# A change to a kernel

A Trainium2 kernel in raw Bass. Each change is traced through the code before it is run; then its result is given, and at the end why.

## The inputs

The reference program's inputs, by name, type and shape:

~~~text
L0_attn_a_u: float32 [16, 256, 128]
L0_attn_a_A_log: float32 [64]
L0_attn_a_D: float32 [128]
L0_attn_a_C_re: float32 [128, 64]
L0_attn_a_C_im: float32 [128, 64]
L0_attn_a_log_dt: float32 [128]
L0_attn_b_W_attn: float32 [768, 128]
L0_attn_b_W_proj: float32 [128, 512]
L0_ffn_Wg: float32 [128, 8]
L0_ffn_bg: float32 [8]
L0_ffn_W1: float32 [8, 128, 256]
L0_ffn_b1: float32 [8, 256]
L0_ffn_W2: float32 [8, 256, 128]
L0_ffn_b2: float32 [8, 128]
~~~

## The kernel

This version passes the check below. Parts that the changes do not touch are left out, as marked.

~~~python
import math
from contextlib import ExitStack
from dataclasses import dataclass
import numpy as np
import concourse.bass as bass
from concourse import mybir
F32 = mybir.dt.float32
F16 = mybir.dt.float16
U32 = mybir.dt.uint32
I32 = mybir.dt.int32
ALU = mybir.AluOpType
ACT = mybir.ActivationFunctionType
AX_X = mybir.AxisListType.X
P = 128
BATCH, SEQ, D = 16, 256, 128
HALVES = SEQ // P
TILES = BATCH * HALVES
STATES = 64
EXPERTS, HIDDEN = 8, 256
HBLK = HIDDEN // P
HEADS, SETS = 16, 4
HD = D // HEADS
# ... lines 23 to 28 stand in the diff
FFN_TILES = 4
FFN_CHUNKS = TILES // FFN_TILES
CH = FFN_TILES * P
QUADS, LANES = 4, 4
SLOT = 32
SCALE = 1.0 / math.sqrt(HD)
PAIRS = SETS // 2
TILE = 3 * BANK
BOTH = None
STEPS_Q = (((0, 0, 0), (1, 0, 0), (2, 1, BOTH)),
# ... lines 39 to 42 left out
STEPS_B = 4 * QUADS
PROBS = 7
KEYS, SWAPPED = SETS, SETS + 1
RDEN_MIN, RDEN_MAX = 1e-15, 1e25
MASKED = -1e38
WSCALE = 64.0
W_MIN, W_MAX, B1_MAX = 2.0 ** -3, 2.0 ** 7, 2.0 ** 13
B2_SCALE = 4.0
COMB = FFN_TILES * EXPERTS
COMB_ROWS = 3 * COMB
# ... lines 53 to 59 stand in the diff
    f = np.arange(SEQ)
    ang = 2.0 * np.pi * np.outer(f, n) / FREQ
    cos, sin = np.cos(ang), -np.sin(ang)
    nyq = np.cos(np.pi * n)
    sin_packed = sin.copy()
    sin_packed[0] = nyq
    forward = np.concatenate([cos, sin_packed])
    cos_last = cos[:P].copy()
    cos_last[0] = nyq
    taps = np.concatenate([cos, sin, cos_last])
    weight = np.full((SEQ, 1), 2.0 / FREQ)
    weight[0] = 1.0 / FREQ
    inverse = np.concatenate([weight * cos, np.concatenate([nyq[None] / FREQ, (weight * sin)[1:]])])
    def by_sample(m):
        return np.ascontiguousarray(m.T.reshape(HALVES, P, m.shape[0]).transpose(1, 0, 2)).astype(np.float32)
    inv = np.ascontiguousarray(inverse.reshape(4, P, SEQ).transpose(1, 0, 2)).astype(np.float32)
    return by_sample(forward), by_sample(taps), inv
def shape_constants():
    forward, taps, inverse = dft_constants()
    k = np.arange(P)[:, None]
    return {
# ... lines 81 to 87 stand in the diff
        "c_expert": np.tile(np.arange(EXPERTS, dtype=np.float32), (P, FFN_TILES, 1)),
    }
def build(nc, dr, out):
    with ExitStack() as ctx:
        build_in(nc, dr, out, ctx)
def build_in(nc, dr, out, ctx):
    def sb(name, shape, dt=F32, of=ctx):
        return of.enter_context(nc.sbuf_tensor(name, shape, dt))
    def sem(name):
        return ctx.enter_context(nc.semaphore(name))
    psum = ctx.enter_context(nc.psum_tensor("psum", [P, 8 * BANK], F32))
    def bank(n):
        return psum[:, n * BANK:(n + 1) * BANK]
    stream = sb("stream", [P, TILES, D])
    mixed = sb("mixed", [P, TILES, D])
    good = sb("good", [P, 2])
    bad = sb("bad", [1, 1], I32)
    bad_weights, bad_scores = sb("bad_weights", [1, 1]), sb("bad_scores", [1, 1])
    widest = sb("widest", [P, 2 * EXPERTS])
    extent = sb("extent", [P, 4])
    extents = sb("extents", [1, 4])
    within = sb("within", [1, 4])
    normed = sb("normed", [P, TILES, D])
    stats = sb("stats", [P, TILES, 6])
    meanvar = sb("meanvar", [P, TILES, 2])
    rstd = sb("rstd", [P, TILES])
# ... lines 114 to 120 stand in the diff
    bg = sb("bg", [P, EXPERTS])
    w1 = sb("w1_parts", [P, 2, EXPERTS, HIDDEN], F16)
    b1 = sb("b1", [P, EXPERTS * HBLK + EXPERTS])
    w2 = sb("w2_parts", [P, 2, EXPERTS * HBLK, D], F16)
    b2, b2_parts = sb("b2", [EXPERTS, D]), sb("b2_parts", [COMB_ROWS, CH], F16)
    eye_half = sb("eye_half", [P, P], F16)
    wqkv = sb("wqkv", [P, (SETS + 2) * D])
    wqkv_parts = sb("wqkv_parts", [P, 2, SETS + 2, D], F16)
    wproj = sb("wproj", [P, SETS, D])
    xt, xt_parts = sb("xt", [P, 2, CH]), sb("xt_parts", [P, 2, 2, CH], F16)
    logits, top = sb("logits", [P, 2, FFN_TILES, EXPERTS]), sb("top", [P, 2, FFN_TILES, 8])
    top_at, top_no = sb("top_at", [P, 2, FFN_TILES, 8], U32), sb("top_no", [P, 2, FFN_TILES, 2])
    gap, wpair = sb("gap", [P, 2, FFN_TILES]), sb("wpair", [P, 2, 2, FFN_TILES])
    pick = sb("pick", [P, 2, 2, FFN_TILES, EXPERTS])
    comb, comb_y = sb("comb", [P, 2, FFN_TILES, EXPERTS]), sb("comb_y", [P, 2, FFN_TILES, EXPERTS])
# ... lines 136 to 153 stand in the diff
        yhat = sb("yhat", [P, 2, 4, BANK], of=own)
    with ExitStack() as own:
        at_x = sb("at_x", [P, 2, 2, SEQ], F16, of=own)
        parts = sb("parts", [P, 2, 2, SETS + 2, SEQ], F16, of=own)
        qstack = sb("qstack", [P, 2, QUADS, SETS, SEQ], F16, of=own)
        kstack = sb("kstack", [P, 2, QUADS, SEQ], F16, of=own)
        vstack = sb("vstack", [P, 2, HALVES, 2 * HD + HEADS * SLOT], of=own)
        with ExitStack() as inner:
            sb("prob_first_steps", [P, 2, TILE], of=inner)
            hidden_first = sb("hidden_first", [P, HRING, HBLK, CH], of=inner)
# ... lines 164 to 172 left out
    with ExitStack() as own:
        hidden_whole = sb("hidden_whole", [P, HRING, HBLK, CH], of=own)
        gen_w1 = sb("gen_w1", [P, EXPERTS, HIDDEN], of=own)
        gen_w2 = sb("gen_w2", [P, EXPERTS * HBLK, D], of=own)
    with ExitStack() as own:
        gen_xt = sb("gen_xt", [P, SEQ], of=own)
        gen_qk = sb("gen_qk", [P, SETS + 1, SEQ], of=own)
        gen_v = sb("gen_v", [P, HALVES, D], of=own)
# ... lines 181 to 188 left out
        o_h = sb("gen_out", [P, SETS * HALVES, HD], of=own)
        gen_tok, gen_rows = sb("gen_out_tokens", [P, SETS * D], of=own), sb("gen_out_rows", [P, SETS * P], of=own)
    BH = BATCH * HEADS
    kept_x = nc.dram_tensor("kept_x", [P, TILES, D], F32, kind="Internal").ap()
    scratch = nc.dram_tensor("qk_parts", [2, ROWS, QUADS, SETS + 2, SEQ], F16, kind="Internal").ap()
    dq = nc.dram_tensor("gen_q", [BH, SETS, HD, SEQ], F32, kind="Internal").ap()
    dk = nc.dram_tensor("gen_k", [BH, HD, SEQ], F32, kind="Internal").ap()
    dv = nc.dram_tensor("gen_v_rows", [BH, SEQ, HD], F32, kind="Internal").ap()
    do = nc.dram_tensor("gen_o", [BH, SETS, SEQ, HD], F32, kind="Internal").ap()
    x_tiles = dr["L0_attn_a_u"].rearrange("b (h p) m -> p (b h) m", p=P)
# ... lines 199 to 210 stand in the diff
        agg: object
        eps: object
        rstd: object
        out: object
    def new_norm(tag):
# ... lines 216 to 224 stand in the diff
        "transformed", "multiplied", "combined", "inverted", "conv_out"))
    xt_up, xt_copied, xt_high, xt_low, logit_up, routed, gap_exp = (sem(n) for n in (
        "xt_up", "xt_copied", "xt_high", "xt_low", "logits_up", "routed", "gap_exp"))
    combt_up, combt_copied, base_up, based = (sem(n) for n in ("comb_t_up", "comb_t_copied", "base_up", "based"))
    hid_up, relued, low_first, low_second, down_up, accum = (sem(n) for n in (
        "hidden_up", "relued", "low_first_half", "low_second_half", "down_up", "accumulated"))
    STEPS = 14
    STACK = 2 * 2 * LANES * 16
    ranged, range_up, counted, count_up, judged = (sem(n) for n in (
        "weight_ranged", "weight_range_up", "counted", "count_up", "judged"))
    zeroed, at_up, at_high, at_low, qkv_up, hi_done, lo_done, v_up, v_copied = (sem(n) for n in (
        "v_zeroed", "at_x_up", "at_x_high", "at_x_low", "qkv_up", "qk_high", "qk_low", "v_up", "v_copied"))
    s_parts = [sem(f"parts_stored{i}") for i in range(2)]
    s_stack = [sem(f"stack_landed{i}") for i in range(2)]
    scored, exped, masked, weighed = (sem(n) for n in (
        "scored", "exped", "masked", "weighed"))
    turned, inverted_den, o_normed, rows_up, in_count, projected, attn_done = (sem(n) for n in (
        "out_turned", "den_inverted", "out_normed", "rows_turned", "range_counted", "projected", "attn_done"))
    g_stream, g_weights = sem("gen_stream_landed"), sem("gen_weights_landed")
    g_pe, g_act, g_dve, g_dma = (sem(n) for n in ("gen_tensor", "gen_scalar", "gen_vector", "gen_dma"))
    l_in, l_p, l_v, l_t, l_a, l_out = (sem(n) for n in (
# ... lines 246 to 269 left out
    def gpsimd_norm_rstd(e, norm, i, t0, n):
        e.wait_ge(norm.agg, i + 1)
        e.tensor_scalar(vareps[:, t0:t0 + n], meanvar[:, t0:t0 + n, 1], EPS, None, ALU.add).then_inc(norm.eps, 1)
# ... lines 273 to 275 left out
    def vector_norm_tiles(e, norm, i, x, t0, n):
        e.wait_ge(norm.rstd, i + 1)
        for t in range(t0, t0 + n):
            last = e.tensor_scalar(normed[:, t, :], x[:, t, :], meanvar[:, t, 0:1], rstd[:, t:t + 1],
                                   ALU.subtract, ALU.mult)
        return last
    def vector_norm_out(e, norm, i, x, t0, n):
        vector_norm_tiles(e, norm, i, x, t0, n).then_inc(norm.out, 1)
    def vector_conv_stats(e, ch):
        e.wait_ge(s_x[ch], 16)
        vector_norm_stats(e, conv_norm, ch, stream, ch * CONV_TILES, CONV_TILES)
    def vector_conv_normed(e, ch):
        vector_norm_out(e, conv_norm, ch, stream, ch * CONV_TILES, CONV_TILES)
    def gpsimd_conv_rstd(e, ch):
        gpsimd_norm_rstd(e, conv_norm, ch, ch * CONV_TILES, CONV_TILES)
    def sync_loads(e):
# ... lines 292 to 312 stand in the diff
         .then_inc(s_expw, 16)
        e.dma_start(expert_no[:], dr["c_expert"]).then_inc(s_expw, 16)
        e.dma_start(b1[:], dr["b1_cols"]).then_inc(s_expw, 16)
        e.dma_start(b2[:], dr["L0_ffn_b2"]).then_inc(s_expw, 16)
        e.dma_start(b2_whole[:], dr["b2_blocks"]).then_inc(s_expw, 16)
        e.dma_start(wqkv[:], dr["w_attn_cols"]).then_inc(s_attw, 16)
        e.dma_start(wproj[:], dr["w_proj_rows"]).then_inc(s_attw, 16)
    def sync_keep(e):
        for ch in range(CONV_CHUNKS):
# ... lines 322 to 398 stand in the diff
            for flat, cut in ((w1_flat, w1), (w2_flat, w2), (qkv_flat, wqkv_parts))]
    def scalar_cut_weights(e):
        for i, (whole, landed) in enumerate(((w1_flat, s_w1), (w2_flat, s_w2))):
            e.wait_ge(landed, 16)
            e.mul(whole, whole, WSCALE).then_inc(scaled, 1)
            e.wait_ge(scaled, i + 1)
            e.copy(CUTS[i][1][0], whole).then_inc(high_cut, 1)
        e.wait_ge(s_attw, ATTW)
        e.mul(qkv_flat, wqkv[:], WSCALE).then_inc(scaled, 1)
        e.wait_ge(scaled, 3)
        e.copy(CUTS[2][1][0], qkv_flat).then_inc(high_cut, 1)
        e.wait_ge(s_expw, EXPW)
        e.mul(b2_parts[:], b2_whole[:], B2_SCALE).then_inc(b2_high, 1)
    def vector_cut_biases(e):
        low = slice(COMB, 2 * COMB)
        e.tensor_copy(eye_half[:], eye[:])
        e.wait_ge(b2_high, 1)
        e.scalar_tensor_tensor(out=b2_parts[low, :], in0=b2_whole[low, :], scalar=B2_SCALE, in1=b2_parts[low, :],
                               op0=ALU.mult, op1=ALU.subtract).then_inc(b2_cut, 1)
    def gpsimd_low_weights(e, n):
        for i, (flat, (high, low)) in enumerate(CUTS):
            share = flat.shape[1] // CONV_CHUNKS
            cols = slice(n * share, (n + 1) * share)
# ... lines 422 to 425 left out
    def tensor_forward(e, ch, pos):
        un = normed[:, ch * CONV_TILES:(ch + 1) * CONV_TILES, :].rearrange("p (b h) m -> p h b m", h=HALVES)
        i = FORWARD_ORDER[pos]
        if pos == 0:
            e.wait_ge(s_forward, 16)
            e.wait_ge(conv_norm.out, ch + 1)
        if ch:
            e.wait_ge(multiplied, 8 * (ch - 1) + 4 * (pos // 2) + 3 + pos % 2)
        for h in range(HALVES):
            last = e.matmul(bank(pos), forward[:, h, i * P:(i + 1) * P], un[:, h], start=(h == 0),
                            stop=(h == HALVES - 1))
        last.then_inc(transformed, 1)
    def vector_products(e, ch):
        for f in range(2):
            re, im = bank(2 * f), bank(2 * f + 1)
# ... lines 441 to 444 left out
            for n, (src, k) in enumerate(((re, f), (im, 2 + f), (re, 2 + f), (im, last_cos))):
                e.tensor_tensor(prod[:, f, n, :].rearrange("p (b m) -> p b m", m=D),
                                src.rearrange("p (b m) -> p b m", m=D),
                                khat[:, k:k + 1, :].to_broadcast([P, CONV_BATCHES, D]), ALU.mult)\
                 .then_inc(multiplied, 1)
    def gpsimd_combine(e, ch):
        s = ch % 2
        if ch >= 2:
            e.wait_ge(inverted, HALVES * (ch - 1))
        for f in range(2):
            e.wait_ge(multiplied, 8 * ch + 4 * f + 2)
            e.tensor_tensor(yhat[:, s, f, :], prod[:, f, 0, :], prod[:, f, 1, :], ALU.subtract).then_inc(combined, 1)
# ... lines 457 to 462 stand in the diff
                e.wait_ge(conv_out, HALVES * (ch - 1) + h + 1)
            for i in range(4):
                last = e.matmul(bank(4 + h), inverse[:, i, h * P:(h + 1) * P], yhat[:, ch % 2, i, :], start=(i == 0),
                                stop=(i == 3))
            last.then_inc(inverted, 1)
    def vector_residual(e, ch):
        for h in range(HALVES):
            e.wait_ge(inverted, HALVES * ch + h + 1)
            half = stream[:, ch * CONV_TILES:(ch + 1) * CONV_TILES, :].rearrange("p (b h) m -> p h b m", h=HALVES)[:, h]
            e.tensor_tensor(half, bank(4 + h).rearrange("p (b m) -> p b m", m=D), half, ALU.add).then_inc(conv_out, 1)
    def bias_bank(m, ch):
        return bank(6) if m is second and ch == 0 else bank(7)
# ... lines 475 to 491 left out
    def tensor_xt(e, m, ch):
# ... lines 493 to 496 left out
        for i in range(FFN_TILES):
            last = e.transpose(bank(6)[:, i * P:(i + 1) * P], normed[:, ch * FFN_TILES + i, :], eye[:])
        last.then_inc(xt_up, 1)
    def scalar_xt(e, m, ch):
# ... lines 501 to 504 left out
        e.copy(xt[:, s, :], bank(6)).then_inc(xt_copied, 1)
        if not m.whole:
            e.copy(xt_parts[:, s, 0, :], bank(6)).then_inc(xt_high, 1)
# ... lines 508 to 522 left out
    def vector_top(e, m, ch):
        n, s = m.at + ch, ch % 2
        e.wait_ge(logit_up, n + 1)
        e.tensor_tensor(logits[:, s], bias_bank(m, ch)[:, 0:FFN_TILES * EXPERTS].rearrange("p (t e) -> p t e", e=EXPERTS),
                        bg[:].rearrange("p (a e) -> p a e", a=1).to_broadcast([P, FFN_TILES, EXPERTS]), ALU.add)\
# ... lines 528 to 537 left out
    def scalar_gap(e, m, ch):
        n, s = m.at + ch, ch % 2
        e.wait_ge(routed, STEPS * n + 4)
        e.activation(gap[:, s, :], gap[:, s, :], ACT.Exp).then_inc(gap_exp, 1)
    def vector_pick(e, m, ch):
# ... lines 543 to 547 left out
        e.tensor_scalar(wpair[:, s, 1, :], gap[:, s, :], 1.0, None, ALU.add).then_inc(routed, 1)
# ... lines 549 to 551 left out
        e.tensor_tensor(wpair[:, s, 1, :], wpair[:, s, 0, :], gap[:, s, :], ALU.mult).then_inc(routed, 1)
        for k in range(2):
            last = e.tensor_tensor(pick[:, s, k], expert_no[:],
                                   top_no[:, s, :, k:k + 1].to_broadcast([P, FFN_TILES, EXPERTS]), ALU.is_equal)
        last.then_inc(routed, 1)
    def vector_comb(e, m, ch):
# ... lines 558 to 560 left out
        for k in range(2):
            last = e.tensor_tensor(pick[:, s, k], pick[:, s, k],
                                   wpair[:, s, k, :].rearrange("p (t a) -> p t a", a=1).to_broadcast(
                                       [P, FFN_TILES, EXPERTS]), ALU.mult)
# ... lines 565 to 568 left out
        e.tensor_tensor(comb[:, s], pick[:, s, 0], pick[:, s, 1], ALU.add).then_inc(routed, 1)
        whole = comb[:, s].rearrange("p t x -> p (t x)")
        e.wait_ge(routed, at + 11)
        e.tensor_copy(comb_parts[:, s, 0:2, :], whole.rearrange("p (a c) -> p a c", a=1).to_broadcast([P, 2, COMB]))\
         .then_inc(routed, 1)
        e.tensor_scalar(comb_y[:, s], comb[:, s], 1.0 if m.whole else 1.0 / WSCALE, None, ALU.mult).then_inc(routed, 1)
# ... lines 575 to 579 left out
    def tensor_comb_t(e, m, ch):
# ... lines 581 to 583 left out
        if m.whole:
            for i in range(FFN_TILES):
                last = e.transpose(bank(6)[0:EXPERTS, i * P:(i + 1) * P], comb[:, s, i, :], eye[:])
        else:
            e.wait_ge(xt_high, n + 1)
            last = e.matmul(bank(6)[0:COMB_ROWS, 0:P], comb_parts[:, s].rearrange("p k c -> p (k c)"), eye_half[:],
                            start=True, stop=True)
        last.then_inc(combt_up, 1)
    def scalar_comb_t(e, m, ch):
# ... lines 593 to 596 left out
        if m.whole:
            e.copy(comb_t[:, s, :], bank(6)[0:EXPERTS, :]).then_inc(combt_copied, 1)
        else:
            e.copy(comb_rows[:, s, :], bank(6)[0:COMB_ROWS, 0:P]).then_inc(combt_copied, 1)
# ... lines 601 to 611 left out
    def vector_base(e, m, ch):
# ... lines 613 to 615 left out
        e.scalar_tensor_tensor(out=m.y[:, t0:t0 + FFN_TILES, :], in0=bias_bank(m, ch).rearrange("p (t m) -> p t m", m=D),
                               scalar=1.0 if m.whole else 1.0 / B2_SCALE, in1=m.x[:, t0:t0 + FFN_TILES, :],
                               op0=ALU.mult, op1=ALU.add).then_inc(based, 1)
    def tensor_up(e, m, ch, ex):
# ... lines 620 to 623 left out
        for k in range(HBLK):
# ... lines 625 to 627 left out
            cols = slice(k * P, (k + 1) * P)
            if m.whole:
                e.matmul(bank(u % 4), m.w1[:, ex, cols], xt[:, s, :], start=True, stop=True).then_inc(hid_up, 1)
            else:
                for n, (w_part, x_part) in enumerate(PRODUCTS):
                    last = e.matmul(bank(u % 4), m.w1[:, w_part, ex, cols], xt_parts[:, s, x_part, :],
                                    start=(n == 0), stop=(n == len(PRODUCTS) - 1))
                last.then_inc(hid_up, 1)
    def scalar_relu(e, m, ch, ex):
        i = (m.at + ch) * EXPERTS + ex
        r = i % HRING
        scale = 1.0 if m.whole else 1.0 / WSCALE
        for k in range(HBLK):
# ... lines 641 to 645 left out
            last = e.activation(m.hidden[:, r, k, :], bank(u % 4), ACT.Relu, scale=scale, bias=bias)
            if not m.whole:
                last = e.activation(m.hidden_parts[:, r, 0, k, :], bank(u % 4), ACT.Relu, scale=scale, bias=bias)
# ... lines 649 to 663 left out
    def tensor_down(e, m, ch, ex):
        i = (m.at + ch) * EXPERTS + ex
        r, to = i % HRING, bank(down_bank(m, i))
# ... lines 667 to 678 left out
        for t in range(FFN_TILES):
            for n, (h_, w_) in enumerate(terms):
# ... lines 681 to 683 left out
    def vector_accumulate(e, m, ch, ex):
# ... lines 685 to 690 left out
        for t in range(FFN_TILES):
            last = e.scalar_tensor_tensor(out=m.y[:, t0 + t, :], in0=bank(down_bank(m, i))[:, t * P:(t + 1) * P],
                                          scalar=comb_y[:, s, t, ex:ex + 1], in1=m.y[:, t0 + t, :], op0=ALU.mult,
                                          op1=ALU.add)
# ... lines 695 to 715 left out
    def vector_range(e, step):
        if step < EXPERTS:
            for n, part in enumerate((w1[:, 0, step, :],
# ... lines 719 to 728 left out
        elif step == EXPERTS + 1:
            e.wait_ge(range_up, 1)
            e.reduce_max(extents[:], bank(7)[0:1, 0:4 * P].rearrange("a (n p) -> a n p", p=P), AX_X).then_inc(ranged, 1)
        elif step == EXPERTS + 2:
# ... lines 733 to 735 left out
            e.scalar_tensor_tensor(out=within[:, 0:3], in0=extents[:, 0:3], scalar=W_MAX * WSCALE, in1=within[:, 0:3],
                                   op0=ALU.is_le, op1=ALU.mult)
# ... lines 738 to 742 left out
    def tensor_range(e):
        e.wait_ge(based, 2 * FFN_CHUNKS)
        e.wait_ge(ranged, EXPERTS + 1)
        for n in range(4):
            last = e.transpose(bank(7)[0:1, n * P:(n + 1) * P], extent[:, n:n + 1], eye[:])
# ... lines 748 to 750 left out
    def tensor_at_x(e, b):
# ... lines 752 to 758 left out
        for h in range(HALVES):
            last = e.transpose(bank(at_bank(b))[:, h * P:(h + 1) * P], normed[:, HALVES * b + h, :], eye[:])
        last.then_inc(at_up, 1)
    def scalar_at_x_high(e, b):
        e.wait_ge(at_up, b + 1)
        e.copy(at_x[:, b % 2, 0, :], bank(at_bank(b))[:, 0:SEQ]).then_inc(at_high, 1)
    def vector_at_x_high(e, b):
        e.wait_ge(at_up, b + 1)
        e.wait_ge(v_up, b - 1)
        e.tensor_copy(at_x[:, b % 2, 0, :], bank(at_bank(b))[:, 0:SEQ]).then_inc(at_high, 1)
    def vector_at_x_low(e, b):
        e.wait_ge(at_high, b + 1)
        e.tensor_tensor(at_x[:, b % 2, 1, :], bank(at_bank(b))[:, 0:SEQ], at_x[:, b % 2, 0, :], ALU.subtract)\
# ... lines 772 to 776 left out
    def tensor_qk(e, b, j):
# ... lines 778 to 788 left out
        to = bank(qkv_bank(b, j))
        for n, g in enumerate(qkv_sets(j)):
            for i, (w_part, x_part) in enumerate(PRODUCTS):
# ... lines 792 to 800 left out
    def qk_source(b, j):
        if j < 2:
            return bank(qkv_bank(b, j)).rearrange("p (g t) -> p g t", t=SEQ)
        return bank(qkv_bank(b, j))[:, 0:SEQ].rearrange("p (a t) -> p a t", a=1).to_broadcast([P, 2, SEQ])
# ... lines 805 to 807 left out
    def vector_qk_high(e, b, j):
# ... lines 809 to 811 left out
        e.tensor_scalar(qk_places(b, j, 0), qk_source(b, j), 1.0 / WSCALE, None, ALU.mult).then_inc(hi_done, 1)
    def vector_qk_low(e, b, j):
        e.wait_ge(hi_done, 3 * b + j + 1)
        high = qk_places(b, j, 0) if j < 2 else parts[:, b % 2, 0, KEYS:KEYS + 1, :].to_broadcast([P, 2, SEQ])
        e.scalar_tensor_tensor(out=qk_places(b, j, 1), in0=qk_source(b, j), scalar=1.0 / WSCALE, in1=high, op0=ALU.mult,
                               op1=ALU.subtract).then_inc(lo_done, 1)
    def sync_stack(e, b):
# ... lines 819 to 828 left out
        for lane in range(LANES):
            rows = scratch[s, 2 * HD * lane:2 * HD * (lane + 1)]
            for twice in range(2):
                at = slice(SLOT * lane + 2 * HD * twice, SLOT * lane + 2 * HD * (twice + 1))
                e.dma_start(qstack[at, s].rearrange("p c g t -> p c (g t)"),
                            rows[:, :, 0:SETS, :].rearrange("p c g t -> p c (g t)")).then_inc(s_stack[s], 16)
                e.dma_start(kstack[at, s], rows[:, :, KEYS + twice, :]).then_inc(s_stack[s], 16)
    def tensor_v(e, b):
# ... lines 837 to 843 left out
        for h in range(HALVES):
            for i, (w_part, x_part) in enumerate(PRODUCTS):
                last = e.matmul(bank(6)[:, h * P:(h + 1) * P], at_x[:, s, x_part, h * P:(h + 1) * P],
# ... lines 847 to 850 left out
    def v_source():
        return bank(6)[:, 0:HALVES * D].rearrange("p (h n d) -> p h n d", n=HEADS, d=HD)
# ... lines 853 to 856 left out
    def vector_v(e, b):
# ... lines 858 to 860 left out
        e.tensor_scalar(v_places(b), v_source(), 1.0 / WSCALE, None, ALU.mult).then_inc(v_copied, 1)
    def step_of(n):
        return n // STEPS_B, n // 4 % QUADS, n % 4
    def tensor_scores(e, n):
# ... lines 865 to 874 left out
        for i, (lane, keys, pair) in enumerate(STEPS_Q[t]):
            at = slice(SLOT * lane, SLOT * (lane + 1))
# ... lines 877 to 883 left out
    def scalar_exp(e, n):
# ... lines 885 to 888 left out
        e.activation(prob[:, n % PROBS, :], psum[:, TILE * (n % 2):TILE * (n % 2 + 1)], ACT.Exp, scale=SCALE)\
# ... lines 890 to 905 left out
    def weights_of(n, lane, keys, pair):
        t, i = next((t, i) for t, banks in enumerate(STEPS_Q) for i, held in enumerate(banks)
# ... lines 908 to 910 left out
    def tensor_weigh(e, n):
# ... lines 912 to 920 left out
        to = bank(7) if keys == 0 else bank(7)[:, SEQ:2 * SEQ]
# ... lines 922 to 926 left out
    def vector_turn(e, t):
        b, c, _ = step_of(4 * t)
        r = t % 2
        e.wait_ge(weighed, 4 * (t + 1))
        e.transpose(o_tok[:, r, :], bank(7)).then_inc(turned, 1)
# ... lines 932 to 935 left out
        e.tensor_tensor(o_norm[:, :, :, HD * c:HD * (c + 1)].rearrange("p i n d -> p n i d"),
                        heads[:, :, :, 0:HD],
                        rden[:, b % 2, c].rearrange("p n (i a) -> p n i a", a=1).to_broadcast(
                            [P, 2 * 2 * LANES, PAIRS, HD]),
                        ALU.mult).then_inc(o_normed, 1)
# ... lines 941 to 946 left out
    def vector_bounds(e, b, upper):
# ... lines 948 to 952 left out
        if upper:
            e.scalar_tensor_tensor(out=in_bounds[:], in0=rd, scalar=RDEN_MAX, in1=in_bounds[:], op0=ALU.is_le,
                                   op1=ALU.mult).then_inc(in_count, 1)
        else:
            e.scalar_tensor_tensor(out=in_bounds[:], in0=rd, scalar=RDEN_MIN, in1=in_bounds[:], op0=ALU.is_ge,
                                   op1=ALU.mult).then_inc(in_count, 1)
    def project_bank(b):
        return bank(6) if b + 1 < BATCH else bank(7)
# ... lines 961 to 978 left out
    def vector_attended(e, b, h):
# ... lines 980 to 983 left out
        e.tensor_tensor(stream[:, tile, :], project_bank(b)[:, h * P:(h + 1) * P], mixed[:, tile, :], ALU.add)\
# ... lines 985 to 988 left out
    def vector_count(e):
        e.wait_ge(count_up, 1)
        e.reduce_sum(good[0:1, 0:1], bank(6)[0:1, 0:P], AX_X).then_inc(counted, 1)
    def tensor_count(e):
        e.wait_ge(combt_copied, 2 * FFN_CHUNKS)
        e.wait_ge(counted, 1)
        e.transpose(bank(6)[0:1, 0:P], good[:, 1:2], eye[:]).then_inc(count_up, 1)
    def vector_judge(e):
        e.wait_ge(counted, 2)
        e.tensor_scalar(bad_scores[:], good[0:1, 0:1], float(P * P) - 0.5, None, ALU.is_lt)\
# ... lines 999 to 1002 left out
    def vector_conv(e):
        vector_conv_normed(e, 1)
        vector_conv_stats(e, 2)
        e.wait_ge(khat_copied, 2)
        for ch in range(CONV_CHUNKS):
            vector_products(e, ch)
            if ch + 2 < CONV_CHUNKS:
                vector_conv_normed(e, ch + 2)
            if ch + 3 < CONV_CHUNKS:
                vector_conv_stats(e, ch + 3)
# ... lines 1013 to 1019 left out
        e.wait_ge(s_expw, EXPW)
# ... lines 1021 to 1027 left out
        for ch in range(CONV_CHUNKS):
            gpsimd_combine(e, ch)
            gpsimd_low_weights(e, ch)
            if ch + 3 < CONV_CHUNKS:
                gpsimd_conv_rstd(e, ch + 3)
            if ch == 1:
                gpsimd_route_rstd(e, first, 0)
            if ch == 3:
                gpsimd_xt_low(e, first, 0)
    def tensor_conv(e):
        for ch in range(CONV_CHUNKS):
            if ch + 1 < CONV_CHUNKS:
# ... lines 1040 to 1045 stand in the diff
                e.wait_ge(s_expw, EXPW)
                tensor_logits(e, first, 0)
            tensor_inverse(e, ch)
    def tensor_route(e, m, ch, ex):
        if ex == 1:
            tensor_xt(e, m, ch)
        elif ex == 2:
            tensor_logits(e, m, ch)
        elif ex == 5:
            tensor_comb_t(e, m, ch)
# ... lines 1056 to 1090 left out
    def tensor_first(e):
        e.wait_ge(low_cut, CONV_CHUNKS)
        e.wait_ge(b2_cut, 1)
        e.wait_ge(s_attw, ATTW)
        for ch in range(FFN_CHUNKS):
# ... lines 1096 to 1126 left out
    def scalar_first(e):
        e.wait_ge(s_expw, EXPW)
# ... lines 1129 to 1131 left out
        for ch in range(FFN_CHUNKS):
# ... lines 1133 to 1150 left out
    def vector_first(e):
        e.wait_ge(low_cut, CONV_CHUNKS)
        e.wait_ge(s_attw, ATTW)
        vector_combine(e, first, 0)
        for ch in range(FFN_CHUNKS):
# ... lines 1156 to 1189 left out
        for ch in range(FFN_CHUNKS):
# ... lines 1191 to 1205 left out
        for ch in range(FFN_CHUNKS):
# ... lines 1207 to 1232 left out
        for ch in range(FFN_CHUNKS):
# ... lines 1234 to 1240 left out
        for ch in range(FFN_CHUNKS):
# ... lines 1242 to 1276 left out
        for ch in range(FFN_CHUNKS):
# ... lines 1278 to 1380 left out
        for ch in range(FFN_CHUNKS):
# ... lines 1382 to 1389 left out
        for ch in range(FFN_CHUNKS):
# ... lines 1391 to 1396 left out
        for ch in range(FFN_CHUNKS):
# ... lines 1398 to 1409 left out
        for ch in range(FFN_CHUNKS):
# ... lines 1411 to 1413 left out
    def sync_general(e):
# ... lines 1415 to 1419 left out
        e.dma_start(gen_masked[:], dr["c_masked"]).then_inc(g_dma, 16)
        for b in range(BATCH):
            heads = slice(b * HEADS, (b + 1) * HEADS)
# ... lines 1423 to 1454 left out
        for ch in range(FFN_CHUNKS):
            sync_store(e, gen_second, ch, s_stored)
        e.wait_ge(s_stored, 2 * 16 * FFN_CHUNKS)
    def tensor_general(e):
# ... lines 1459 to 1461 left out
        for b in range(BATCH):
            if b:
                e.wait_ge(g_dma, 16 + WROTE * b)
            for h in range(HALVES):
                last = e.transpose(psum[:, h * P:(h + 1) * P], normed[:, HALVES * b + h, :], eye[:])
            last.then_inc(g_pe, 1)
            e.wait_ge(g_act, 2 * b + 1)
            for g in range(SETS + 1):
                e.matmul(psum[:, (g + 1) * BANK:(g + 1) * BANK + SEQ], wqkv[:, g * D:(g + 1) * D], gen_xt[:], start=True,
                         stop=True)
            for h in range(HALVES):
                last = e.matmul(psum[:, (6 + h) * BANK:(6 + h) * BANK + D], gen_xt[:, h * P:(h + 1) * P],
                                wqkv[:, (SETS + 1) * D:(SETS + 2) * D], start=True, stop=True)
            last.then_inc(g_pe, 1)
        e.wait_ge(g_dma, 16 + WROTE * BATCH)
        with e.Fori(0, BH) as i:
# ... lines 1478 to 1484 left out
            for g in range(SETS):
                for k in range(HALVES):
                    for h in range(HALVES):
                        at = (SETS + g) * BANK + (k * HALVES + h) * P
                        last = e.transpose(psum[:, at:at + P], weights[:, g * HALVES + h, k * P:(k + 1) * P], eye[:])
# ... lines 1490 to 1499 left out
        for t in range(TILES):
            e.wait_ge(g_dma, 16 + WROTE * BATCH + 16 * HEADS * (t + 1))
            for g in range(SETS):
                last = e.transpose(psum[:, g * P:(g + 1) * P], gen_tok[:, g * D:(g + 1) * D], eye[:])
            last.then_inc(g_pe, 1)
            e.wait_ge(g_act, 2 * BATCH + t + 1)
            for g in range(SETS):
                last = e.matmul(psum[:, BANK:BANK + D], gen_rows[:, g * P:(g + 1) * P], wproj[:, g, :], start=(g == 0),
# ... lines 1508 to 1511 left out
    def scalar_general(e):
        scalar_general_experts(e, gen_first)
        e.wait_ge(accum, GEN)
        for b in range(BATCH):
            e.wait_ge(g_pe, 2 * b + 1)
            e.copy(gen_xt[:], psum[:, 0:SEQ]).then_inc(g_act, 1)
# ... lines 1518 to 1520 left out
            for g in range(SETS + 1):
                e.copy(gen_qk[:, g, :], psum[:, (g + 1) * BANK:(g + 1) * BANK + SEQ])
            for h in range(HALVES):
                last = e.copy(gen_v[:, h, :], psum[:, (6 + h) * BANK:(6 + h) * BANK + D])
            last.then_inc(g_act, 1)
        e.wait_ge(g_dma, 16 + WROTE * BATCH)
        with e.Fori(0, BH) as i:
            e.wait_ge(l_v, i * VN + 3)
            for n in range(SETS * HALVES):
                last = e.activation(weights[:, n, :], raw[:, n // HALVES, n % HALVES, :], ACT.Exp, scale=SCALE,
# ... lines 1531 to 1533 left out
            e.copy(turned_w[:].rearrange("p g n -> p (g n)"), psum[:, SETS * BANK:2 * SETS * BANK]).then_inc(l_a, 1)
        for t in range(TILES):
            e.wait_ge(g_pe, 2 * BATCH + 2 * t + 1)
            e.copy(gen_rows[:], psum[:, 0:SETS * P]).then_inc(g_act, 1)
        e.wait_ge(g_dve, TILES)
        scalar_general_experts(e, gen_second)
    def vector_general(e):
# ... lines 1541 to 1543 left out
        with e.Fori(0, BH) as i:
            e.wait_ge(l_p, i * PEN + 1)
            for g in range(SETS):
                last = e.tensor_tensor(raw[:, g], psum[:, g * BANK:g * BANK + HALVES * SEQ].rearrange(
                    "p (h k) -> p h k", k=SEQ), gen_masked[:], ALU.add)
# ... lines 1549 to 1552 left out
            e.tensor_scalar(shift[:], peak[:], -SCALE, None, ALU.mult).then_inc(l_v, 1)
# ... lines 1554 to 1556 left out
            e.tensor_tensor(weights[:], weights[:], inv_total[:].rearrange("p (n a) -> p n a", a=1).to_broadcast(
                [P, SETS * HALVES, SEQ]), ALU.mult).then_inc(l_v, 1)
            e.wait_ge(l_p, i * PEN + 3)
            e.tensor_copy(o_h[:], psum[:, 0:SETS * HALVES * HD].rearrange("p (n d) -> p n d", d=HD)).then_inc(l_v, 1)
        for t in range(TILES):
            e.wait_ge(g_pe, 2 * BATCH + 2 * t + 2)
            e.tensor_tensor(stream[:, t, :], psum[:, BANK:BANK + D], mixed[:, t, :], ALU.add).then_inc(g_dve, 1)
# ... lines 1564 to 1572 left out
        with e.If(e.value_load(bad[0:1, 0:1], min_val=0, max_val=1)):
            body(e)
    def sync_program(e):
        sync_loads(e)
        sync_keep(e)
        for b in range(BATCH):
            sync_stack(e, b)
        for ch in range(FFN_CHUNKS):
            sync_store(e, second, ch, s_stored)
        unless_good(e, sync_general)
# ... lines 1583 to 1588 stand in the diff
        gpsimd_second(e)
        unless_good(e, gpsimd_general)
    def scalar_program(e):
        scalar_taps(e)
        scalar_cut_weights(e)
        scalar_xt(e, first, 0)
        scalar_gap(e, first, 0)
        scalar_first(e)
        scalar_attention(e)
        scalar_second(e)
# ... lines 1599 to 1611 left out
        tensor_second(e)
        unless_good(e, tensor_general)
    block = ctx.enter_context(nc.Block())
    block.sync(sync_program)
    block.gpsimd(gpsimd_program)
    block.scalar(scalar_program)
    block.vector(vector_program)
    block.tensor(tensor_program)
OUT_SHAPE = (BATCH, SEQ, D)
def kernel(**inputs):
# ... lines 1622 to 1628 stand in the diff
        .reshape(P, SETS, D))
    b2 = np.asarray(inputs["L0_ffn_b2"])
    arrays["b1_cols"] = np.ascontiguousarray(
        np.concatenate([np.asarray(inputs["L0_ffn_b1"]).reshape(EXPERTS * HBLK, P), b2]).T)
    blocks = np.zeros((3, FFN_TILES, EXPERTS, FFN_TILES, D), np.float32)
    for t in range(FFN_TILES):
        blocks[:, t, :, t] = b2
    arrays["b2_blocks"] = blocks.reshape(COMB_ROWS, CH)
    arrays.update(shape_constants())
    nc = bacc.Bacc("TRN2", target_bir_lowering=False, num_devices=1)
    dr = {k: nc.dram_tensor(k, a.shape, mybir.dt.from_np(a.dtype), kind="ExternalInput").ap()
          for k, a in arrays.items()}
    out = nc.dram_tensor("out", OUT_SHAPE, F32, kind="ExternalOutput").ap()
    build(nc, dr, out)
    r = run_bass_kernel_spmd(nc, [arrays], core_ids=[0])
    return r.results[0]["out"]
~~~

## The check

Each version is built for the chip and then run in the instruction-level simulator with its race detector on. The run must end, and the outputs must be finite and agree with the reference within bounds. A version can fail by a data race, a semaphore race, a deadlock, NaN or inf, wrong values, a read of memory that it has not written, or a refusal by the build. The simulator fills memory that was never written with NaN and refuses most reads of bytes that still belong to an earlier tile.

## Change 1, to the kernel above

~~~diff
--- before.py
+++ after.py
@@ -23,6 +23,11 @@
 EPS = 1e-5
 FREQ = 2 * SEQ
 BANK = 512
+QUARTER = 64
+QUARTERS = SEQ // QUARTER
+GROUPS = D // 4
+GRIDS = ((0, 8), (8, 16), (16, 32), (32, 48), (48, 64))
+GPSIMD_GRID = 3
 CONV_BATCHES = 4
 CONV_CHUNKS = BATCH // CONV_BATCHES
 CONV_TILES = CONV_BATCHES * HALVES
@@ -53,7 +58,6 @@
 PRODUCTS = ((0, 0), (0, 1), (1, 0))
 HRING = 4
 LAG = 2
-ERING = 8
 ROWS = 2 * LANES * HD
 def dft_constants():
     n = np.arange(SEQ)
@@ -81,7 +85,6 @@
         "c_forward": forward,
         "c_taps": taps,
         "c_inverse": inverse,
-        "c_ramp": np.tile(np.arange(SEQ, dtype=np.float32), (P, 1)),
         "c_eye": np.eye(P, dtype=np.float32),
         "c_masked": np.stack([np.where(np.arange(SEQ)[None, :] <= k + P * h, 0.0, MASKED) for h in range(HALVES)],
                              axis=1).astype(np.float32),
@@ -114,7 +117,6 @@
     vareps = sb("vareps", [P, TILES])
     minus_half = sb("minus_half", [P, TILES])
     eye = sb("eye", [P, P])
-    ramp = sb("ramp", [P, SEQ])
     in_bounds = sb("in_bounds", [P, P])
     expert_no = sb("expert_no", [P, FFN_TILES, EXPERTS])
     wg = sb("wg", [P, EXPERTS])
@@ -136,18 +138,18 @@
     comb_t = sb("comb_t", [EXPERTS, 2, CH])
     comb_parts, comb_rows = sb("comb_parts", [P, 2, 3, COMB], F16), sb("comb_rows", [COMB_ROWS, 2, P], F16)
     with ExitStack() as own:
-        a_log, c_re = sb("a_log", [P, STATES], of=own), sb("c_re", [P, STATES], of=own)
-        log_dt, skip_d = sb("log_dt", [P, 1], of=own), sb("skip_d", [P, 1], of=own)
+        tap_cols = sb("tap_in", [P, 2 * 2 * GROUPS + QUARTER + 1], of=own)
+        skip_d = sb("skip_d", [1, D], of=own)
         forward = sb("forward", [P, HALVES, 4 * P], of=own)
         taps = sb("taps", [P, HALVES, 5 * P], of=own)
         inverse = sb("inverse", [P, 4, SEQ], of=own)
         w1_whole = sb("w1_whole", [P, EXPERTS, HIDDEN], of=own)
         w2_whole = sb("w2_whole", [P, EXPERTS * HBLK, D], of=own)
         b2_whole = sb("b2_whole", [COMB_ROWS, CH], of=own)
-        neg_a, dt, z = sb("neg_a", [P, STATES], of=own), sb("dt", [P, 1], of=own), sb("z", [P, STATES], of=own)
-        decay = sb("decay", [P, ERING, SEQ], of=own)
-        chain = sb("chain", [P, 2, SEQ], of=own)
-        spread = sb("spread", [P, ERING, P], of=own)
+        neg_a, dt, z = sb("neg_a", [P, 1], of=own), sb("dt", [P, 2 * GROUPS], of=own), sb("z", [P, 2 * GROUPS], of=own)
+        leap = sb("leap", [P, QUARTERS, 2 * GROUPS], of=own)
+        powers = sb("powers", [P, 2 * GROUPS, QUARTER], of=own)
+        weight = sb("weight", [P, 2 * GROUPS, 2, QUARTERS], of=own)
         ktap = sb("ktap", [P, HALVES, D], of=own)
         khat = sb("khat", [P, 5, D], of=own)
         prod = sb("prod", [P, 2, 4, BANK], of=own)
@@ -199,12 +201,12 @@
     out_tiles = out.rearrange("b (h p) m -> p (b h) m", p=P)
     w1_rows = dr["L0_ffn_W1"].rearrange("e d h -> d e h")
     w2_rows = dr["L0_ffn_W2"].rearrange("e (k p) d -> p (e k) d", p=P)
-    s_small, s_forward, s_dft, s_w1, s_w2, s_expw, s_attw = (sem(n) for n in (
-        "landed_small", "landed_forward", "landed_dft", "landed_w1", "landed_w2", "landed_expert_rows",
-        "landed_attn_weights"))
+    s_cols, s_small, s_forward, s_taps, s_inverse, s_w1, s_w2, s_expw, s_attw = (sem(n) for n in (
+        "landed_tap_cols", "landed_small", "landed_forward", "landed_taps", "landed_inverse", "landed_w1", "landed_w2",
+        "landed_expert_rows", "landed_attn_weights"))
     s_x = [sem(f"landed_x{i}") for i in range(CONV_CHUNKS)]
     s_kept, s_stored = sem("kept_x_stored"), sem("out_stored")
-    SMALL, DFT, EXPW, ATTW = 6 * 16, 2 * 16, 6 * 16, 2 * 16
+    SMALL, EXPW, ATTW = 2 * 16, 6 * 16, 2 * 16
     @dataclass
     class Norm:
         stats: object
@@ -216,9 +218,11 @@
         return Norm(*(sem(f"{tag}_{n}") for n in ("bn_stats", "bn_aggr", "var_eps", "rstd", "normed")))
     conv_norm, expert_norm, mixed_norm = new_norm("conv"), new_norm("expert"), new_norm("mixed")
     half_ready = sem("minus_half_set")
-    dt_ready, z_ready, decayed, spread_up, chained, tapped, skip_added = (sem(n) for n in (
-        "neg_a_dt", "z_ready", "decayed", "spread_ready", "chained", "tapped", "skip_added"))
+    dt_ready, z_ready, leaped, weight_zeroed, weight_ready, gridded, gridded_too, powered, tapped = (sem(n) for n in (
+        "neg_a_dt", "z_ready", "leaped", "weight_zeroed", "weight_ready", "gridded", "gridded_by_gpsimd", "powered",
+        "tapped"))
     ktap_copied, khat_up, khat_copied = sem("ktap_copied"), sem("khat_up"), sem("khat_copied")
+    ktap_moved, skip_added = sem("ktap_moved"), sem("skip_added")
     scaled, high_cut, low_cut = (sem(n) for n in ("weights_scaled", "high_cut", "low_cut"))
     b2_high, b2_cut = sem("b2_high_cut"), sem("b2_cut")
     transformed, multiplied, combined, inverted, conv_out = (sem(n) for n in (
@@ -292,21 +296,17 @@
         def load_x(i):
             tiles = slice(i * CONV_TILES, (i + 1) * CONV_TILES)
             e.dma_start(stream[:, tiles, :], x_tiles[:, tiles, :]).then_inc(s_x[i], 16)
-        e.dma_start(a_log[:], dr["L0_attn_a_A_log"].rearrange("(a n) -> a n", a=1).to_broadcast([P, STATES]))\
-         .then_inc(s_small, 16)
-        e.dma_start(log_dt[:], dr["L0_attn_a_log_dt"].rearrange("(p a) -> p a", a=1)).then_inc(s_small, 16)
-        e.dma_start(ramp[:], dr["c_ramp"]).then_inc(s_small, 16)
-        e.dma_start(c_re[:], dr["L0_attn_a_C_re"]).then_inc(s_small, 16)
-        e.dma_start(eye[:], dr["c_eye"]).then_inc(s_small, 16)
-        e.dma_start(skip_d[:], dr["L0_attn_a_D"].rearrange("(p a) -> p a", a=1)).then_inc(s_small, 16)
+        e.dma_start(tap_cols[:], dr["tap_cols"]).then_inc(s_cols, 16)
         load_x(0)
         e.dma_start(forward[:], dr["c_forward"]).then_inc(s_forward, 16)
+        e.dma_start(taps[:], dr["c_taps"]).then_inc(s_taps, 16)
+        e.dma_start(skip_d[:], dr["L0_attn_a_D"].rearrange("(a n) -> a n", a=1)).then_inc(s_small, 16)
+        load_x(1)
+        e.dma_start(eye[:], dr["c_eye"]).then_inc(s_small, 16)
+        e.dma_start(inverse[:], dr["c_inverse"]).then_inc(s_inverse, 16)
+        load_x(2)
         e.dma_start(w1_whole[:], w1_rows).then_inc(s_w1, 16)
-        load_x(1)
         e.dma_start(w2_whole[:], w2_rows).then_inc(s_w2, 16)
-        e.dma_start(taps[:], dr["c_taps"]).then_inc(s_dft, 16)
-        e.dma_start(inverse[:], dr["c_inverse"]).then_inc(s_dft, 16)
-        load_x(2)
         load_x(3)
         e.dma_start(wg[:], dr["L0_ffn_Wg"]).then_inc(s_expw, 16)
         e.dma_start(bg[:], dr["L0_ffn_bg"].rearrange("(a n) -> a n", a=1).to_broadcast([P, EXPERTS]))\
@@ -322,77 +322,90 @@
             tiles = slice(ch * CONV_TILES, (ch + 1) * CONV_TILES)
             e.wait_ge(conv_out, HALVES * (ch + 1))
             e.dma_start(kept_x[:, tiles], stream[:, tiles]).then_inc(s_kept, 16)
-    FORWARD_AT = (26, 34, 42, 50)
+    log_dt, tap_ramp = tap_cols[:, 2 * GROUPS:4 * GROUPS], tap_cols[:, 4 * GROUPS:4 * GROUPS + QUARTER]
     def scalar_taps(e):
-        e.wait_ge(s_small, SMALL)
-        e.activation(neg_a[:], a_log[:], ACT.Exp)
-        e.activation(dt[:], log_dt[:], ACT.Exp).then_inc(dt_ready, 1)
+        e.wait_ge(s_cols, 16)
+        e.activation(neg_a[:], tap_cols[:, 4 * GROUPS + QUARTER:], ACT.Exp)
+        e.activation(dt[:], log_dt, ACT.Exp).then_inc(dt_ready, 1)
         e.wait_ge(z_ready, 1)
-        for n in range(STATES):
-            if n >= ERING and n % 2:
-                e.wait_ge(chained, (n - ERING) // 2 + 1)
-            elif n >= ERING:
-                e.wait_ge(tapped, (n - ERING) // 2 + 1)
-            e.activation(decay[:, n % ERING, :], ramp[:], ACT.Exp, scale=z[:, n:n + 1]).then_inc(decayed, 1)
-        e.wait_ge(tapped, STATES // 2 + 2)
-        for h in range(HALVES):
-            last = e.copy(ktap[:, h, :], bank(6 + h)[:, 0:P])
+        for q in range(QUARTERS):
+            last = e.activation(leap[:, q, :], z[:], ACT.Exp, scale=float(QUARTER * q))
+        last.then_inc(leaped, 1)
+        for i, (lo, hi) in enumerate(GRIDS):
+            if i == GPSIMD_GRID:
+                e.wait_ge(gridded_too, 1)
+            else:
+                e.wait_ge(gridded, i + (i < GPSIMD_GRID))
+            piece = powers[:, lo:hi, :].rearrange("p n l -> p (n l)")
+            e.activation(piece, piece, ACT.Exp).then_inc(powered, 1)
+        e.wait_ge(tapped, 1)
+        for s in range(2):
+            last = e.copy(*ktap_move(s, 1))
         last.then_inc(ktap_copied, 1)
         for i, (lo, hi) in enumerate(((0, 4), (4, 5))):
             e.wait_ge(khat_up, i + 1)
-            e.copy(khat[:, lo:hi, :], bank(6 + i)[:, 0:(hi - lo) * P]).then_inc(khat_copied, 1)
+            e.copy(khat[:, lo:hi, :], bank(7 - i)[:, 0:(hi - lo) * P]).then_inc(khat_copied, 1)
+    def ktap_move(s, r):
+        summed = bank(6)[QUARTER * s:QUARTER * (s + 1)].rearrange("p (g s j h r) -> p s r j h g", s=2, j=2, h=HALVES, r=2)
+        placed = ktap[QUARTER * r:QUARTER * (r + 1)].rearrange("p h (s j g) -> p s j h g", s=2, j=2)
+        return placed[:, s], summed[:, s, r]
+    def grid(e, i):
+        lo, hi = GRIDS[i]
+        return e.tensor_tensor(powers[:, lo:hi, :],
+                               z[:, lo:hi].rearrange("p (n a) -> p n a", a=1).to_broadcast([P, hi - lo, QUARTER]),
+                               tap_ramp.rearrange("p (a l) -> p a l", a=1).to_broadcast([P, hi - lo, QUARTER]), ALU.mult)
+    def gpsimd_taps(e):
+        e.memset(weight[:], 0.0).then_inc(weight_zeroed, 1)
+        e.wait_ge(z_ready, 1)
+        grid(e, GPSIMD_GRID).then_inc(gridded_too, 1)
     def vector_taps(e):
         e.wait_ge(dt_ready, 1)
-        e.tensor_scalar(z[:], neg_a[:], dt[:, 0:1], -1.0, ALU.mult, ALU.mult).then_inc(z_ready, 1)
+        e.tensor_scalar(z[:], dt[:], neg_a[:, 0:1], -1.0, ALU.mult, ALU.mult).then_inc(z_ready, 1)
+        e.wait_ge(z_ready, 1)
+        grid(e, 0).then_inc(gridded, 1)
+        grid(e, 1).then_inc(gridded, 1)
+        e.wait_ge(leaped, 1)
+        e.wait_ge(weight_zeroed, 1)
+        for j in range(2):
+            rows = slice(j * STATES, (j + 1) * STATES)
+            last = e.tensor_tensor(weight[rows, :, j, :], leap[rows].rearrange("p q n -> p n q"),
+                                   tap_cols[rows, 0:2 * GROUPS].rearrange("p (n a) -> p n a", a=1).to_broadcast(
+                                       [STATES, 2 * GROUPS, QUARTERS]), ALU.mult)
+        last.then_inc(weight_ready, 1)
+        grid(e, 2).then_inc(gridded, 1)
+        vector_conv_stats(e, 0)
+        grid(e, 4).then_inc(gridded, 1)
+        vector_conv_normed(e, 0)
+        e.wait_ge(tapped, 1)
+        for s in range(2):
+            last = e.tensor_copy(*ktap_move(s, 0))
+        last.then_inc(ktap_moved, 1)
         e.wait_ge(s_small, SMALL)
-        for n in range(STATES):
-            r = n % ERING
-            if n == 4:
-                vector_conv_stats(e, 0)
-            if n == 18:
-                vector_conv_normed(e, 0)
-            if n == 40:
-                vector_conv_stats(e, 1)
-            if n % 2:
-                j = n // 2
-                e.wait_ge(decayed, n + 1)
-                if j < 2:
-                    e.tensor_scalar(chain[:, j, :], decay[:, r, :], c_re[:, n:n + 1], None, ALU.mult)\
-                     .then_inc(chained, 1)
-                else:
-                    e.wait_ge(chained, j - 1)
-                    e.scalar_tensor_tensor(out=chain[:, j % 2, :], in0=decay[:, r, :], scalar=c_re[:, n:n + 1],
-                                           in1=chain[:, j % 2, :], op0=ALU.mult, op1=ALU.add).then_inc(chained, 1)
-            else:
-                if n >= ERING:
-                    e.wait_ge(tapped, (n - ERING) // 2 + 1)
-                e.tensor_scalar(spread[:, r, :], eye[:], c_re[:, n:n + 1], None, ALU.mult).then_inc(spread_up, 1)
-        e.wait_ge(chained, STATES // 2)
-        e.tensor_tensor(chain[:, 0, 0:1], chain[:, 0, 0:1], skip_d[:], ALU.add).then_inc(skip_added, 1)
-    def tensor_add_taps(e, rows, columns, first_of_all, final):
-        for h in range(HALVES):
-            last = e.matmul(bank(6 + h)[:, 0:P], rows[:, h * P:(h + 1) * P], columns, start=first_of_all, stop=final)
+        e.wait_ge(ktap_moved, 1)
+        e.tensor_tensor(ktap[0:1, 0, :], ktap[0:1, 0, :], skip_d[:], ALU.add).then_inc(skip_added, 1)
+        vector_conv_stats(e, 1)
+    def tensor_taps(e):
+        e.wait_ge(weight_ready, 1)
+        for g in range(GROUPS):
+            for i, (lo, _) in enumerate(GRIDS):
+                if lo == 2 * g:
+                    e.wait_ge(powered, i + 1)
+            last = e.matmul(bank(6)[:, 16 * g:16 * (g + 1)], powers[:, 2 * g:2 * (g + 1), :].rearrange("p s l -> p (s l)"),
+                            weight[:, 2 * g:2 * (g + 1)].rearrange("p s j q -> p (s j q)"), start=True, stop=True)
         last.then_inc(tapped, 1)
-    def tensor_taps(e):
-        e.wait_ge(s_small, SMALL)
-        for n in range(STATES):
-            if n in FORWARD_AT:
-                tensor_forward(e, 0, FORWARD_AT.index(n))
-            if n % 2 == 0:
-                e.wait_ge(decayed, n + 1)
-                e.wait_ge(spread_up, n // 2 + 1)
-                tensor_add_taps(e, decay[:, n % ERING, :], spread[:, n % ERING, :], n == 0, False)
+        for pos in range(2):
+            tensor_forward(e, 0, pos)
+        e.wait_ge(s_taps, 16)
+        e.wait_ge(ktap_copied, 1)
         e.wait_ge(skip_added, 1)
-        tensor_add_taps(e, chain[:, 1, :], eye[:], False, False)
-        tensor_add_taps(e, chain[:, 0, :], eye[:], False, True)
-        e.wait_ge(s_dft, DFT)
-        e.wait_ge(ktap_copied, 1)
         for i, (lo, hi) in enumerate(((0, 4), (4, 5))):
             for k in range(lo, hi):
                 for h in range(HALVES):
-                    last = e.matmul(bank(6 + i)[:, (k - lo) * P:(k - lo + 1) * P], taps[:, h, k * P:(k + 1) * P],
+                    last = e.matmul(bank(7 - i)[:, (k - lo) * P:(k - lo + 1) * P], taps[:, h, k * P:(k + 1) * P],
                                     ktap[:, h, :], start=(h == 0), stop=(h == HALVES - 1))
             last.then_inc(khat_up, 1)
+        for pos in range(2, 4):
+            tensor_forward(e, 0, pos)
     w1_flat, w2_flat = (w[:].rearrange("p e h -> p (e h)") for w in (w1_whole, w2_whole))
     qkv_flat = mixed[:, TILES - (SETS + 2):TILES, :].rearrange("p t m -> p (t m)")
     CUTS = [(flat, [cut[:, k].rearrange("p e h -> p (e h)") for k in range(2)])
@@ -457,6 +470,8 @@
             e.wait_ge(multiplied, 8 * ch + 4 * f + 4)
             e.tensor_tensor(yhat[:, s, 2 + f, :], prod[:, f, 2, :], prod[:, f, 3, :], ALU.add).then_inc(combined, 1)
     def tensor_inverse(e, ch):
+        if ch == 0:
+            e.wait_ge(s_inverse, 16)
         e.wait_ge(combined, 4 * (ch + 1))
         for h in range(HALVES):
             if ch:
@@ -1040,6 +1055,7 @@
                 for pos in range(4):
                     tensor_forward(e, ch + 1, pos)
             if ch == 2:
+                e.wait_ge(s_small, SMALL)
                 e.wait_ge(khat_copied, 2)
                 tensor_xt(e, first, 0)
             if ch == 3:
@@ -1583,6 +1599,7 @@
     def gpsimd_program(e):
         e.memset(minus_half[:], -0.5).then_inc(half_ready, 1)
         e.wait_ge(half_ready, 1)
+        gpsimd_taps(e)
         gpsimd_conv(e)
         gpsimd_first(e)
         gpsimd_attention(e)
@@ -1622,7 +1639,14 @@
     import concourse.bacc as bacc
     from concourse.bass_utils import run_bass_kernel_spmd
     arrays = {k: np.ascontiguousarray(v) for k, v in inputs.items()
-              if k not in ("L0_attn_b_W_attn", "L0_attn_b_W_proj", "L0_ffn_b1", "L0_attn_a_C_im")}
+              if k not in ("L0_attn_b_W_attn", "L0_attn_b_W_proj", "L0_ffn_b1", "L0_attn_a_C_im",
+                           "L0_attn_a_C_re", "L0_attn_a_A_log", "L0_attn_a_log_dt")}
+    c_re = np.asarray(inputs["L0_attn_a_C_re"]).reshape(2, 2, GROUPS, STATES).transpose(1, 3, 2, 0)
+    log_dt = np.asarray(inputs["L0_attn_a_log_dt"]).reshape(2, 2, 1, GROUPS).transpose(1, 2, 3, 0)
+    arrays["tap_cols"] = np.ascontiguousarray(np.concatenate(
+        [c_re.reshape(P, 2 * GROUPS), np.broadcast_to(log_dt, c_re.shape).reshape(P, 2 * GROUPS),
+         np.tile(np.arange(QUARTER, dtype=np.float32), (P, 1)),
+         np.tile(np.asarray(inputs["L0_attn_a_A_log"]), 2)[:, None]], axis=1))
     arrays["w_attn_cols"] = np.ascontiguousarray(np.asarray(inputs["L0_attn_b_W_attn"]).T)
     arrays["w_proj_rows"] = np.ascontiguousarray(
         np.asarray(inputs["L0_attn_b_W_proj"]).T.reshape(SETS, QUADS, LANES, HD, D).transpose(2, 1, 3, 0, 4)
~~~

### Trace

1. The diff, hunk by hunk.
   - Constants: QUARTER=64, QUARTERS=4, GROUPS=32, GRIDS over 0..64, GPSIMD_GRID=3. ERING, `c_ramp` and `ramp` go.
   - Conv scope: `tap_cols` [P,193], `skip_d` [1,128], `neg_a` [P,1], `dt` and `z` [P,64], `leap` [P,4,64], `powers` [P,64,64], `weight` [P,64,2,4]. `decay`, `chain` and `spread` go.
   - Semaphores: `s_cols`, `s_taps` and `s_inverse` are new, SMALL becomes 32, and several tap semaphores are added.
   - `sync_loads`: reordered.
   - Taps on four engines: rewritten, using banks 6 and 7.
   - `tensor_inverse` waits on `s_inverse`. `tensor_conv` waits on `s_small` at ch 2. `gpsimd_taps` is called before `gpsimd_conv`.
   - Host: packs `tap_cols`.

2. Host packing. `C_re` [128,64] reshapes to (s,j,g,n) and transposes to (j,n,g,s): row 64j+n, column 2g+s, for channel 64s+32j+g. `log_dt` becomes (j,1,g,s) and broadcasts over n, so its columns match. The ramp adds 64 columns and A_log one, tiled twice so that row 64j+n holds A_log[n]. The width is 64+64+64+1=193, equal to 2*2*32+64+1. The slices 64:128, 128:192 and 192: name the right parts.

3. First values. Scalar waits `s_cols` at 16, writes `neg_a`, then `dt` with `dt_ready`. The increment sits on the later of two in-order ScalarE instructions. Vector waits 1, writes z = -dt*neg_a with `z_ready`, and waits on that before `grid(e, 0)`. GpSimd also waits `z_ready`, and its read of the ramp follows the load through s_cols, dt_ready and z_ready.

4. Do the grid counts line up? Vector increments `gridded` for grids 0, 1, 2, 4, giving 1, 2, 3, 4. Scalar asks for `i + (i < GPSIMD_GRID)`: 1, 2, 3 for i=0, 1, 2. At i=3 it asks `gridded_too` 1, and at i=4 it asks 4+0=4. Each wait names the write it needs, and only one engine increments each semaphore. The in-place exponentials produce `powered` 1..5. Tensor waits at g=0, 4, 8, 16, 24 for 1..5, since lo is 0, 8, 16, 32, 48. A group 2g..2g+1 never straddles a grid, as every bound is even.

5. Is all of `weight` written before the matmul? GpSimd zeroes it, and `weight_zeroed` 1 gates Vector. Vector then fills weight[0:64,:,0,:] and weight[64:128,:,1,:], with the increment on the second. The two SBUF inputs `leap[rows]` and `tap_cols[rows]` both start at partition 64j, so the different-quadrant hang of the Trainium skill's VectorE page cannot arise. `leap` is complete, because `leaped` sits on q=3 after q=0..2 in order.

6. Arithmetic. The stationary operand has columns 64s+l and the moving one 8s'+4j'+q. Output row 64s+l, column 16g+8s'+4j'+q sums over (j,n). Zeros in `weight` keep only j=j', leaving the sum over n of C*exp(z*l)*exp(64q*z). The s=s' entries are the taps at time 64q+l; the cross entries are ignored. g=0 writes columns 0..15, g=16 writes 256..271, g=31 writes 496..511. Each has start=True. That clears written-bits for the bank but no data, and nothing accumulates later, so earlier groups survive.

7. `ktap_move`. The PSUM factorisation (g s j h r) gives 32*2*2*2*2=512 with q=2h+r. `summed[:, s, r]` is [64, j, h, g], from partitions 64s. `placed[:, s]` is [64, j, h, g] into ktap[64r+l, h, 64s+32j+g]. Time is 128h+64r+l, the layout the taps transform reads. Three free dimensions on each side fit a 4-D pattern, and starts are 0 or 64. Scalar covers r=1 and Vector r=0, so all 128 rows are written. Time zero is ktap[0,0,:], where `skip_d` is added after `ktap_moved` 1 and `s_small` 32.

8. Can the two movers collide? Both wait `tapped` 1. Scalar reads bank 6 partitions 0..63 at odd r, Vector the same partitions at even r, and then both read 64..127. No semaphore orders these reads. The PSUM page of the Trainium skill says ScalarE and VectorE reads in one bank and quadrant raise a collision on silicon even at disjoint columns. The bytes differ and neither side writes PSUM, so no byte-level race exists. Vector reaches it after stats 0, grid 4 and eight normalising instructions that need GpSimd's rstd; Scalar arrives straight from its last exponential. Overlap in time is possible, not certain. Whether the simulator counts a read against a read is not settled by the printed lines. This stays as the open risk.

9. Bank reuse after the moves. Forward pos 0, 1 write banks 0, 1. Then Tensor waits `ktap_copied` and `skip_added`, the latter issued after `ktap_moved`, so every read of bank 6 is finished. The khat products go to `bank(7 - i)`: bank 7 for four blocks, bank 6 columns 0..127 for the fifth. Scalar copies the same banks after `khat_up` 1 and 2. Bank 7 has no earlier reader here. At ch 2 `khat_copied` 2 stands before `tensor_xt` reuses bank 6.

10. Is there a cycle? Vector's `vector_conv_normed(e, 0)` needs the GpSimd rstd. GpSimd needs only `z_ready` before its conv part, whose opening lines are left out. Vector issues grid 4, the last that Tensor's taps matmuls need, before `vector_conv_normed(e, 0)`, so `tapped` does not depend on Vector's later wait. Tensor's forward needs `conv_norm.out` 1, issued before Vector waits `tapped`. Vector then does stats 1, normed 1 and stats 2 in the old sequence. No cycle appears.

11. Loads whose waits moved. `taps` is gated by `s_taps`, `inverse` by the ch 0 wait. `eye` first serves Tensor in `tensor_xt` at ch 2, after `s_small` 32; Vector's `eye_half` copy follows its own wait in `vector_taps`. All partial counts are avoided: SMALL is exactly two loads.

12. Space and aliasing. The scope grows by 5884 bytes and `ramp` gives back 1024. The scope is near 89 KB beside roughly 93 KB of visible common buffers, clear of 208 KB. Later scopes reuse these addresses, so does the shift matter? `hidden_first` now covers the tail of `khat` and most of `prod`. Its writes follow `hid_up`, which follows Tensor's last inverse, which follows `combined` and so `multiplied`. `powers` has its last read before `tapped`, far earlier than attention. These overlaps are ordered.

13. Weighing. Counts, layout, written bytes and waits close. The riskiest access is the paired read of bank 6 in step 8; as a byte race it is closed by `e.wait_ge(tapped, 1)` on both readers and by `ktap_copied` and `skip_added` before the rewrite, but not as a bank conflict. A fault there would be option B, and possible, not certain. The forecast is a pass, with that reservation.

Verdict before the run: it passes the check (chance of passing: 66 in 100).

### Result

The version failed with a data race.

~~~text
PsumBankConflict: PSUM bank conflict (core 0): Activation READ(psum) and the earlier DVE READ(psum) both use PSUM bank 6, partitions 0-31, and nothing orders them: the earlier instruction is DVE instruction #32 and engine Activation is only synchronized with DVE instructions through #23.
Prior Instruction I-5413 : DVE TensorCopy wait:S[tapped]>=1 out=[dt.float32@ktap_set:[[256, 64], [32, 2], [128, 2], [1, 32]]] in=[dt.float32@psum_set+3072:[[4096, 64], [2, 4], [16, 32]]] 
Current Instruction I-2483 : ACT TensorCopy wait:S[tapped]>=1 out=[dt.float32@ktap_set+16384:[[256, 64], [32, 2], [128, 2], [1, 32]]] in=[dt.float32@psum_set+3073:[[4096, 64], [2, 4], [16, 32]]] 
~~~

## Trying a fix

Step 8 found it. The message pairs DVE instruction #32 with an Activation read, both gated only by `tapped`; bank 6, partitions 0-31, offsets +3072 and +3073 are its r=0 and r=1 reads. Making Scalar wait for Vector's `ktap_moved` orders both pairs using an existing signal.

~~~diff
--- before.py
+++ after.py
@@ -340,4 +340,5 @@
             e.activation(piece, piece, ACT.Exp).then_inc(powered, 1)
         e.wait_ge(tapped, 1)
+        e.wait_ge(ktap_moved, 1)
         for s in range(2):
             last = e.copy(*ktap_move(s, 1))
~~~

`ktap_moved` rises on Vector's second copy, so both Vector reads of bank 6 precede both Scalar reads. Vector reaches those copies after stats, grid 4 and normalising, none of which on the printed lines needs `ktap_copied`, so no cycle appears. Tensor still waits for `ktap_copied` and `skip_added` before rewriting bank 6. No space or count changes. The remaining risk is a later fault, such as reuse of the shifted scope by left-out lines; a pass is likelier. Chance of passing: 82 in 100.

The patched version passed the check.

The run confirms that `e.wait_ge(ktap_moved, 1)` orders the two readers and builds no cycle; the patched version was not run on a chip. It is a cure: both of Vector's `ktap_move` reads of bank 6 now end before Scalar's first `ktap_move` read starts. Given up is any overlap of the two pairs of copies. Letting Vector wait for `ktap_copied` before its copies is another place to set the order.

## Why change 1 failed

The Trainium skill's PSUM page gives the rule: two engines on one bank and 32-partition quadrant need an order, reads against reads included. Before the change Scalar alone emptied the tap banks, so no second reader existed.

A chip would be harmed when the copies overlap in time: the page measured such ScalarE and VectorE reads raising `PSUM_COLLISION` and mostly returning wrong data. This kernel was not run on a chip.

The trace in hindsight. Step 8 went wrong in its weighing. It stated that "No semaphore orders these reads" and cited the PSUM page, yet left the case as possible.

It weighed when each engine would arrive ("Overlap in time is possible, not certain"), though the question was whether anything orders the two. It also let the forecast rest on whether the simulator counts a read against a read, while the page that it cited already makes that case a fault on silicon.

Evaluating `bank(6)[QUARTER * s:QUARTER * (s + 1)]` for `ktap_move(s, 1)` and `ktap_move(s, 0)` gives the same partitions for both engines, with `tapped` as the wait they share. That settled it before the run.

Step 13 repeated the error. It granted that the access was not closed as a bank conflict, yet again called a fault possible, not certain, and forecast a pass. The waits it names do not help: `wait_ge(tapped, 1)` orders the readers after the matmuls, and `ktap_copied` and `skip_added` protect the later rewrite of the bank. The grid counts in step 4 and the 5884-byte growth in step 12 recount correctly.

To carry over. When a change lets two of TensorE, ScalarE and VectorE access one PSUM bank, work out each engine's partitions: in any shared 32-partition quadrant the accesses need an order by semaphores, direct or through other engines, even if both are reads of different columns.
